# Last batch's tail: GpSimd takes over the variance step for the first three tiles, and the final tile is finished and stored in two halves from two queues

A Trainium2 kernel in raw Bass, reviewed for correctness before it was run.

## The reference

~~~python
import numpy as np
import jax
import jax.numpy as jnp
def _softmax(x, axis=-1):
    return jax.nn.softmax(x, axis=axis)
def _gelu(x):
    return jax.nn.gelu(x, approximate=True)
def _silu(x):
    return jax.nn.silu(x)
def _sigmoid(x):
    return jax.nn.sigmoid(x)
def _layernorm(x, axis=-1, eps=1e-05):
    m = jnp.mean(x, axis=axis, keepdims=True)
    v = jnp.var(x, axis=axis, keepdims=True)
    return (x - m) / jnp.sqrt(v + eps)
def _scatter_add(tgt, idx, src, axis=0):
    return tgt.at[idx].add(src)
def _segment_sum(src, seg, n):
    return jax.ops.segment_sum(src, seg, n)
kernel_name = 'mk_cond_seq_d1_seqx_r2_a484a7'
def setup_inputs(seed: int=0):
    np.random.seed(seed)
    _w = jnp.asarray
    def _rec_inputs():
        import jax
        import jax.numpy as jnp
        _rk = jax.random.key(seed)
        x = -7.109e-05 + 0.9999 * jax.random.normal(jax.random.fold_in(_rk, 1), (16, 512, 512), jnp.float32)
        _lenS = 512 - jax.random.randint(jax.random.fold_in(_rk, 7), (16,), 0, max(1, 512 // 4) + 1, jnp.int32)
        _lenS2 = 512 - jax.random.randint(jax.random.fold_in(_rk, 8), (16,), 0, max(1, 512 // 4) + 1, jnp.int32)
        itok_B_0_2 = jax.random.randint(jax.random.fold_in(_rk, 11), (16,), 0, 3, jnp.int32)
        return (x, itok_B_0_2)
    x, itok_B_0_2 = _rec_inputs()
    def _L0_cond_setup():
        import jax, jax.numpy as jnp
        import numpy as np
        H = 512
        EPS = 1e-05
        def _gelu(x):
            return jax.nn.gelu(x, approximate=False)
        key = jax.random.key(seed)
        ks = jax.random.split(key, 16)
        s = 1.0 / np.sqrt(H)
        inp = {'x': jax.random.normal(ks[0], (64, 512, H), dtype=jnp.float32), 'condition': jax.random.randint(ks[1], (64,), 0, 3), 'w1_nr': jax.random.normal(ks[2], (H, H), dtype=jnp.float32) * s, 'b1_nr': jnp.zeros((H,), dtype=jnp.float32), 'w2_nr': jax.random.normal(ks[3], (H, H), dtype=jnp.float32) * s, 'b2_nr': jnp.zeros((H,), dtype=jnp.float32), 'w1_tsr': jax.random.normal(ks[4], (H, H), dtype=jnp.float32) * s, 'b1_tsr': jnp.zeros((H,), dtype=jnp.float32), 'w2_tsr': jax.random.normal(ks[5], (H, H), dtype=jnp.float32) * s, 'b2_tsr': jnp.zeros((H,), dtype=jnp.float32), 'w1_sr': jax.random.normal(ks[6], (H, 2 * H), dtype=jnp.float32) * s, 'b1_sr': jnp.zeros((2 * H,), dtype=jnp.float32), 'w2_sr': jax.random.normal(ks[7], (2 * H, H), dtype=jnp.float32) * (1.0 / np.sqrt(2 * H)), 'b2_sr': jnp.zeros((H,), dtype=jnp.float32), 'w3_sr': jax.random.normal(ks[8], (H, H), dtype=jnp.float32) * s, 'b3_sr': jnp.zeros((H,), dtype=jnp.float32), 'gamma': jnp.ones((H,), dtype=jnp.float32), 'beta': jnp.zeros((H,), dtype=jnp.float32)}
        return inp
    _L0_cond_all = _L0_cond_setup()
    _L0_cond_in = {k: v for k, v in _L0_cond_all.items() if k in ('w1_nr', 'b1_nr', 'w2_nr', 'b2_nr', 'w1_tsr', 'b1_tsr', 'w2_tsr', 'b2_tsr', 'w1_sr', 'b1_sr', 'w2_sr', 'b2_sr', 'w3_sr', 'b3_sr', 'gamma', 'beta')}
    del _L0_cond_all
    return {'x': x, 'itok_B_0_2': itok_B_0_2, 'L0_cond_w1_nr': _L0_cond_in['w1_nr'], 'L0_cond_b1_nr': _L0_cond_in['b1_nr'], 'L0_cond_w2_nr': _L0_cond_in['w2_nr'], 'L0_cond_b2_nr': _L0_cond_in['b2_nr'], 'L0_cond_w1_tsr': _L0_cond_in['w1_tsr'], 'L0_cond_b1_tsr': _L0_cond_in['b1_tsr'], 'L0_cond_w2_tsr': _L0_cond_in['w2_tsr'], 'L0_cond_b2_tsr': _L0_cond_in['b2_tsr'], 'L0_cond_w1_sr': _L0_cond_in['w1_sr'], 'L0_cond_b1_sr': _L0_cond_in['b1_sr'], 'L0_cond_w2_sr': _L0_cond_in['w2_sr'], 'L0_cond_b2_sr': _L0_cond_in['b2_sr'], 'L0_cond_w3_sr': _L0_cond_in['w3_sr'], 'L0_cond_b3_sr': _L0_cond_in['b3_sr'], 'L0_cond_gamma': _L0_cond_in['gamma'], 'L0_cond_beta': _L0_cond_in['beta']}
def reference(x, itok_B_0_2, L0_cond_w1_nr, L0_cond_b1_nr, L0_cond_w2_nr, L0_cond_b2_nr, L0_cond_w1_tsr, L0_cond_b1_tsr, L0_cond_w2_tsr, L0_cond_b2_tsr, L0_cond_w1_sr, L0_cond_b1_sr, L0_cond_w2_sr, L0_cond_b2_sr, L0_cond_w3_sr, L0_cond_b3_sr, L0_cond_gamma, L0_cond_beta):
    import jax
    import jax.numpy as jnp
    def _L0_cond_ref(x, condition, w1_nr, b1_nr, w2_nr, b2_nr, w1_tsr, b1_tsr, w2_tsr, b2_tsr, w1_sr, b1_sr, w2_sr, b2_sr, w3_sr, b3_sr, gamma, beta):
        import jax, jax.numpy as jnp
        import numpy as np
        H = 512
        EPS = 1e-05
        def _gelu(x):
            return jax.nn.gelu(x, approximate=False)
        out_nr = _gelu(jnp.einsum('bth,hk->btk', x, w1_nr) + b1_nr)
        out_nr = jnp.einsum('bth,hk->btk', out_nr, w2_nr) + b2_nr
        out_tsr = _gelu(jnp.einsum('bth,hk->btk', x, w1_tsr) + b1_tsr)
        out_tsr = jnp.einsum('bth,hk->btk', out_tsr, w2_tsr) + b2_tsr
        h = _gelu(jnp.einsum('bth,hk->btk', x, w1_sr) + b1_sr)
        h = _gelu(jnp.einsum('bth,hk->btk', h, w2_sr) + b2_sr)
        out_sr = jnp.einsum('bth,hk->btk', h, w3_sr) + b3_sr
        c = condition[:, None, None]
        out = jnp.where(c == 0, out_nr, jnp.where(c == 1, out_tsr, jnp.where(c == 2, out_sr, jnp.zeros_like(x))))
        y = x + out
        mu = jnp.mean(y, axis=-1, keepdims=True)
        var = jnp.mean((y - mu) ** 2, axis=-1, keepdims=True)
        return (y - mu) * jax.lax.rsqrt(var + EPS) * gamma + beta
    x = _L0_cond_ref(x, itok_B_0_2, L0_cond_w1_nr, L0_cond_b1_nr, L0_cond_w2_nr, L0_cond_b2_nr, L0_cond_w1_tsr, L0_cond_b1_tsr, L0_cond_w2_tsr, L0_cond_b2_tsr, L0_cond_w1_sr, L0_cond_b1_sr, L0_cond_w2_sr, L0_cond_b2_sr, L0_cond_w3_sr, L0_cond_b3_sr, L0_cond_gamma, L0_cond_beta)
    return x
_drawn_inputs = setup_inputs
def setup_inputs(seed=0):
    import zlib
    import numpy as np
    out = dict(_drawn_inputs(seed))
    spreads = {'L0_cond_b1_nr': (0.0, 0.1),
     'L0_cond_b2_nr': (0.0, 0.1),
     'L0_cond_b1_tsr': (0.0, 0.332),
     'L0_cond_b2_tsr': (0.0, 0.1),
     'L0_cond_b1_sr': (0.0, 0.319),
     'L0_cond_b2_sr': (0.0, 0.1),
     'L0_cond_b3_sr': (0.0, 0.1),
     'L0_cond_gamma': (1.0, 0.2),
     'L0_cond_beta': (0.0, 0.1)}
    factors = {}
    for name, (base, spread) in spreads.items():
        noise = np.random.default_rng([zlib.crc32(name.encode()), seed]).standard_normal(out[name].shape)
        drawn = base * np.exp(spread * noise) if base else spread * noise
        out[name] = jnp.asarray(drawn.astype(out[name].dtype))
    for name, factor in factors.items():
        out[name] = (out[name] * factor).astype(out[name].dtype)
    return out
~~~

## The kernel before

This version passed the check below.

~~~python
from contextlib import ExitStack
import concourse.bass as bass
from concourse import mybir
P = 128
NBATCH = 16
T = 512
H = 512
HC = H // P
TT = T // P
EPS = 1e-5
NR, TSR, SR, NONE = 0, 1, 2, 3
W1, W2, W3 = {NR: 0, SR: 8, TSR: 28}, {NR: 4, SR: 16, TSR: 32}, {SR: 24}
N_WCHUNK = 36
PAIRS = {"nr": (0, 4), "sr1": (4, 4), "sr2": (8, 4), "sr3": (12, 2), "tsr": (14, 4)}
B1, B2 = {NR: 0, TSR: 4, SR: 8}, {SR: 16}
N_BCOL = 20
R_GAMMA, R_BETA, N_ROW = 3, 4, 5
POOL_FIRST = [("sr1", 0), ("sr1", 1)]
POOL_SR = [("sr2", 0), ("sr1", 2), ("sr1", 3), ("sr2", 1), ("sr2", 2), ("sr2", 3), ("sr3", 0), ("sr3", 1)]
POOL_TSR = [("tsr", n) for n in range(4)]
POOL_ALL = POOL_SR + POOL_TSR
ORDER = ([(0, 0), (0, 1), (1, 0), (1, 1), (2, 0), (3, 0), (2, 1), (3, 1)] +
         [(j, t) for t in (2, 3) for j in range(4)])
ORDER_SR = [(j, t) for j in range(2) for t in range(TT)] + [(j, t) for t in range(TT) for j in (2, 3)]
FINISHED_BY_OTHERS_END = 3
N_WARM, N_WARM_SHORT = 9, 14
def conditional_mlp(nc, x, x_t, cond, weights, bias_cols, rows, out):
    fp32, fp32r, i32 = mybir.dt.float32, mybir.dt.float32r, mybir.dt.int32
    ALU, ACT = mybir.AluOpType, mybir.ActivationFunctionType
    ctx = ExitStack()
    with ctx:
        def sb(name, shape, dt=fp32):
            return ctx.enter_context(nc.sbuf_tensor(name, shape, dt))
        def sem(name):
            return ctx.enter_context(nc.semaphore(name))
        w_place = (nc.sbuf_base + 31) // 32 * 32
        sb("w_slab", [P, N_WCHUNK, H])
        w_raw = nc.alloc_sbuf_tensor_at("w_raw", [P, N_WCHUNK, H], fp32, offset=w_place)
        w_lo = nc.alloc_sbuf_tensor_at("w_lo", [P, N_WCHUNK, H], fp32r, offset=w_place)
        w_hi = sb("w_hi", [P, N_WCHUNK, H], fp32r)
        stage = sb("stage", [P, 2, 2, T])
        x_hi = sb("x_hi", [P, HC, T], fp32r)
        x_lo = sb("x_lo", [P, HC, T], fp32r)
        g_hi = sb("g_hi", [P, 4, T], fp32r)
        g_lo = sb("g_lo", [P, 4, T], fp32r)
        y = sb("y", [P, TT, H])
        row = sb("row", [P, N_ROW, H])
        bcol = sb("bcol", [P, N_BCOL])
        cond_sb = sb("cond_sb", [1, NBATCH + 1], i32)
        bn = sb("bn", [P, TT, 6])
        mv = sb("mv", [P, TT, 2])
        var_eps = sb("var_eps", [P, TT])
        rstd = sb("rstd", [P, TT])
        power = sb("power", [P, TT])
        unused = sb("unused", [1, 1])
        bank = [ctx.enter_context(nc.psum_tensor(f"bank{i}", [P, 512], fp32)) for i in range(8)]
        g_hi32 = g_hi[:, :, :].bitcast(fp32)
        ones = nc.const_aps.tensor(1.0, [P, 512], mybir.dt.bfloat16)
        x_hi32 = x_hi[:, :, :].bitcast(fp32)
        w_hi32 = w_hi[:, :, :].bitcast(fp32)
        s_cond, s_pad = sem("s_cond"), sem("s_pad")
        s_const = sem("s_const")
        s_rows = sem("s_rows")
        s_power = sem("s_power")
        s_x_piece = [sem(f"s_x_piece{c}") for c in range(2)]
        s_w_piece = [sem(f"s_w_piece{c}") for c in range(2)]
        s_loaded = {(g, n): sem(f"s_loaded_{g}_{n}") for g, (_, count) in PAIRS.items()
                    for n in range(1 if g == "nr" else 0, count)}
        s_full = [sem(f"s_full{f}") for f in range(2)]
        s_stage = [sem(f"s_stage{f}") for f in range(2)]
        s_hi = sem("s_hi")
        s_first, s_first_w, s_nr = sem("s_first"), sem("s_first_w"), sem("s_nr")
        s_split = {g: sem(f"s_split_{g}") for g in ("sr1", "sr2", "sr3", "tsr")}
        s_x01, s_x23 = sem("s_x01"), sem("s_x23")
        s_h, s_g, s_gs = sem("s_h"), sem("s_g"), sem("s_gs")
        s_y, s_acc = sem("s_y"), sem("s_acc")
        s_row = [sem(f"s_x_row{t}") for t in range(TT)]
        s_xb, s_ev, s_bn, s_mv = sem("s_xb"), sem("s_ev"), sem("s_bn"), sem("s_mv")
        s_moments, s_var = sem("s_moments"), sem("s_var")
        s_own = sem("s_own")
        s_rstd, s_rstd_end = sem("s_rstd"), sem("s_rstd_end")
        s_v, s_v_end = sem("s_v"), sem("s_v_end")
        s_n = sem("s_n")
        s_fin, s_fin_end = sem("s_fin"), sem("s_fin_end")
        s_out = [sem(f"s_out{t}") for t in range(TT)]
        def take(eng, s, n=1):
            eng.wait_ge(s, n)
            eng.sem_inc(s, -n)
        def dispatch(eng, c, body):
            with eng.If_cmp(c, NR, "IS_EQ"):
                body(NR)
            with eng.Else():
                with eng.If_cmp(c, SR, "IS_EQ"):
                    body(SR)
                with eng.Else():
                    with eng.If_cmp(c, TSR, "IS_EQ"):
                        body(TSR)
                    with eng.Else():
                        body(NONE)
        def first_condition(eng):
            eng.wait_ge(s_cond, 16)
            eng.wait_ge(s_pad, 1)
            c = eng.alloc_register(f"condition_{eng.engine.name}")
            eng.reg_load(c, cond_sb[0:1, 0:1])
            return c
        def batch(eng, c, b, step):
            def read_next():
                nxt = cond_sb[0:1, b + 1:b + 2] if isinstance(b, int) else cond_sb[0:1, bass.ds(b + 1, 1)]
                eng.reg_load(c, nxt)
            dispatch(eng, c, lambda kind: step(kind, read_next))
        def n_hidden(kind):
            return {NR: 4, TSR: 4, SR: 8, NONE: 0}[kind]
        def hidden_bank(kind, j):
            if kind != SR:
                return j
            return (3, 2)[j] if j < 2 else 4 + (j - 2) % 4
        def pair(item):
            group, n = item
            first = 2 * (PAIRS[group][0] + n)
            return slice(first, first + 2)
        block = ctx.enter_context(nc.Block())
        @block.sync
        def _(eng):
            x_rows = x.rearrange("b (p c) h -> b p c h", c=TT)
            out_rows = out.rearrange("b (p c) h -> b p c h", c=TT)
            x_halves = x_t.rearrange("b f p n -> (b f) p n")
            def load_pair(item):
                group, n = item
                eng.dma_start(w_raw[:, pair(item), :], weights[PAIRS[group][0] + n].rearrange("p (c n) -> p c n", c=2)
                              ).then_inc(s_loaded[item], 16)
            def tile_of(dram, b, t):
                return dram[bass.ds(b, 1), :, t, :].rearrange("a p h -> p (a h)")
            def store(b, t, finished=s_fin):
                take(eng, finished)
                eng.dma_start(tile_of(out_rows, b, t), y[:, t, :]).then_inc(s_out[t], 16)
            def load_row(b, t):
                eng.dma_start(y[:, t, :], tile_of(x_rows, b, t)).then_inc(s_row[t], 16)
            def load_x(half, f):
                eng.dma_start(stage[:, f, :, :], half.rearrange("p (c n) -> p c n", c=2)).then_inc(s_full[f], 16)
            for c in range(2):
                n = slice(c * T, c * T + T)
                eng.dma_start(stage[:, 0, c, :], x_halves[0][:, n]).then_inc(s_x_piece[c], 16)
                eng.dma_start(w_raw[:, c, :], weights[0][:, n]).then_inc(s_w_piece[c], 16)
            load_x(x_halves[1], 1)
            load_pair(("nr", 1))
            eng.dma_start(bcol[:, :], bias_cols).then_inc(s_const, 16)
            for item in [("nr", 2), ("nr", 3)] + POOL_FIRST:
                load_pair(item)
            eng.dma_start(row[:, :, :].rearrange("p r h -> p (r h)"), rows.rearrange("r h -> (r h)").partition_broadcast(P)
                          ).then_inc(s_rows, 16)
            for f in range(2):
                take(eng, s_stage[f])
                load_x(x_halves[2 + f], f)
            for t in range(TT):
                load_row(0, t)
            landed = POOL_FIRST + POOL_ALL
            for item in POOL_ALL:
                eng.wait_ge(s_loaded[landed[landed.index(item) - 2]], 16)
                load_pair(item)
            def step(b, last=False):
                if not last:
                    for f in range(2):
                        take(eng, s_stage[f])
                        load_x(x_halves[bass.ds(b * 2 + (2 + f), 1), :, :].rearrange("a p n -> p (a n)"), f)
                def reload(t):
                    take(eng, s_out[t], 16)
                    load_row(b, t)
                for t in range(TT):
                    store(b - 1, t)
                    if t >= 2:
                        reload(t - 2)
                reload(2)
                reload(3)
            with eng.Fori(1, NBATCH - 1) as b:
                step(b)
            step(NBATCH - 1, True)
            for t in range(TT):
                store(NBATCH - 1, t, s_fin if t < FINISHED_BY_OTHERS_END else s_fin_end)
            for t in range(TT):
                take(eng, s_out[t], 16)
        @block.tensor
        def _(eng):
            def product(dst, a_hi, a_lo, b_hi, b_lo, first, final):
                eng.matmul(dst, a_hi, b_hi, start=first, stop=False)
                eng.matmul(dst, a_hi, b_lo, start=False, stop=False)
                return eng.matmul(dst, a_lo, b_hi, start=False, stop=final)
            def layer1(kind, j):
                dst, n = bank[hidden_bank(kind, j)][:, :], bass.ts(j % HC, P)
                for c in range(HC):
                    w = W1[kind] + HC * (j // HC) + c
                    sums = product(dst, w_hi[:, w, n], w_lo[:, w, n], x_hi[:, c, :], x_lo[:, c, :], c == 0, c == HC - 1)
                sums.then_inc(s_h, 1)
            def layer2_sr(j, i):
                w, n = W2[SR] + j, bass.ts(i, P)
                return product(bank[i][:, :], w_hi[:, w, n], w_lo[:, w, n], g_hi[:, j % 4, :], g_lo[:, j % 4, :], j == 0, j == 7)
            def last_layer(w, order, claim):
                seen = 0
                for j, t in order:
                    if j == seen:
                        take(eng, s_gs)
                        seen += 1
                    if claim and j == 0:
                        take(eng, s_acc)
                    n = bass.ts(t, P)
                    sums = product(bank[4 + t][:, :], g_hi[:, j, n], g_lo[:, j, n], w_hi[:, w + j, :], w_lo[:, w + j, :],
                                   j == 0, j == HC - 1)
                    if j == HC - 1:
                        sums.then_inc(s_y, 1)
            def x_taken(f):
                eng.sem_inc(s_stage[f], 1)
            def part(j, c, which):
                dst, n, w = bank[j][:, :], bass.ts(j, P), W1[NR] + c
                a, b = (w_lo if which == 2 else w_hi), (x_lo if which == 1 else x_hi)
                return eng.matmul(dst, a[:, w, n], b[:, c, :], start=c == 0 and which == 0, stop=c == HC - 1 and which == 2)
            def step(kind, read_next):
                if kind == NR:
                    take(eng, s_x01, 1)
                    for c in range(2):
                        eng.wait_ge(s_first, c + 1)
                        eng.wait_ge(s_first_w, c + 1)
                        for which in range(3):
                            if which == 1:
                                if c == 0:
                                    eng.wait_ge(s_nr, 1)
                                else:
                                    take(eng, s_x01, 1)
                                    x_taken(0)
                            if which == 2:
                                eng.wait_ge(s_nr, 2 + c)
                            for j in range(HC):
                                part(j, c, which)
                        if c == 0:
                            read_next()
                    take(eng, s_x23, 1)
                    for c in (2, 3):
                        if c == 3:
                            take(eng, s_x23, 1)
                            x_taken(1)
                        eng.wait_ge(s_first, 3 + c)
                        if c == 2:
                            eng.wait_ge(s_nr, 4)
                        for j in range(2):
                            part(j, c, 0)
                            part(j, c, 1)
                        eng.wait_ge(s_nr, 3 + c)
                        for j in range(2):
                            sums = part(j, c, 2)
                            if c == 3:
                                sums.then_inc(s_h, 1)
                    for j in (2, 3):
                        for c in (2, 3):
                            for which in range(3):
                                sums = part(j, c, which)
                        sums.then_inc(s_h, 1)
                    eng.wait_ge(s_nr, 8)
                    last_layer(W2[kind], ORDER, claim=True)
                    return
                take(eng, s_x01, 2)
                x_taken(0)
                take(eng, s_x23, 2)
                x_taken(1)
                if kind == NONE:
                    read_next()
                    return
                if kind == TSR:
                    eng.wait_ge(s_split["tsr"], 4)
                    for j in range(HC):
                        layer1(kind, j)
                        if j == 0:
                            read_next()
                    last_layer(W2[kind], ORDER, claim=True)
                    return
                eng.wait_ge(s_split["sr1"], 2)
                for j in range(4):
                    if j >= 2:
                        take(eng, s_acc)
                    layer1(kind, j)
                    if j == 0:
                        read_next()
                for first in (0, 2, 4):
                    eng.wait_ge(s_split["sr2"], first // 2 + 1)
                    for j in (first, first + 1):
                        if j != 1:
                            take(eng, s_gs)
                        for i in range(HC):
                            if j == 0 and i == 2:
                                take(eng, s_gs)
                            layer2_sr(j, i)
                    if first < 4:
                        for j in (first + 4, first + 5):
                            if j < 6:
                                take(eng, s_acc)
                            eng.wait_ge(s_split["sr1"], 4)
                            layer1(kind, j)
                eng.wait_ge(s_split["sr2"], 4)
                take(eng, s_gs, 2)
                for i in range(HC):
                    layer2_sr(6, i)
                    layer2_sr(7, i).then_inc(s_h, 1)
                eng.wait_ge(s_split["sr3"], 2)
                last_layer(W3[SR], ORDER_SR, claim=False)
            for _ in range(N_WARM):
                eng.matmul(bank[7][:, :], ones[:, 0:P], ones, start=True, stop=True)
            for _ in range(N_WARM_SHORT):
                eng.matmul(bank[7][:, 0:P], ones[:, 0:P], ones[:, 0:P], start=True, stop=True)
            eng.sem_inc(s_acc, 4)
            eng.sem_inc(s_x01, 1)
            eng.sem_inc(s_x23, 1)
            cond_of = first_condition(eng)
            def kinds(b):
                def read_next():
                    eng.reg_load(cond_of, cond_sb[0:1, bass.ds(b + 1, 1)])
                def body(kind):
                    with nc.body(f"tensor_kind_{kind}", valid_engines=[eng.engine]):
                        ahead = eng.mark_branch_hint_location()
                        step(kind, read_next)
                        eng.br("tensor_kinds_end").branch_hint(ahead)
                def test(kind, otherwise):
                    eng.br_cmp(cond_of, kind, on_true=f"tensor_kind_{kind}", on_false=otherwise, comp_op="IS_EQ")
                test(NR, "tensor_not_nr")
                body(NR)
                with nc.body("tensor_not_nr", valid_engines=[eng.engine]):
                    test(SR, "tensor_not_sr")
                body(SR)
                with nc.body("tensor_not_sr", valid_engines=[eng.engine]):
                    test(TSR, f"tensor_kind_{NONE}")
                body(TSR)
                body(NONE)
                nc.switch_bb("tensor_kinds_end")
            with eng.Fori(0, NBATCH) as b:
                kinds(b)
        @block.scalar
        def _(eng):
            def gelu(psum, slot, col, landed=1):
                if landed:
                    take(eng, s_h, landed)
                b = bcol[:, col:col + 1]
                eng.activation(g_hi[:, slot, :], psum, ACT.Gelu, bias=b)
                eng.activation(psum, psum, ACT.Gelu, bias=b).then_inc(s_g, 1)
            def split_x(f):
                take(eng, s_full[f], 16)
                eng.copy(x_hi[:, 2 * f:2 * f + 2, :], stage[:, f, :, :]).then_inc(s_hi, 1)
            def body(kind, read_next, last):
                read_next()
                for j in range(n_hidden(kind)):
                    gelu(bank[hidden_bank(kind, j)][:, :], j % 4, B1[kind] + j)
                if kind == SR:
                    for i in range(HC):
                        gelu(bank[i][:, :], i, B2[SR] + i, (1, 1, 2, 0)[i])
                if not last:
                    split_x(0)
                    split_x(1)
                for t in range(FINISHED_BY_OTHERS_END if last else TT):
                    take(eng, s_v)
                    if kind != NONE:
                        eng.sem_inc(s_acc, 1)
                    take(eng, s_rstd)
                    eng.activation(y[:, t, :], y[:, t, :], ACT.Copy, scale=rstd[:, t:t + 1]).then_inc(s_n, 1)
            eng.dma_start(cond_sb[:, 0:NBATCH], cond.rearrange("(a b) -> a b", a=1)).then_inc(s_cond, 16)
            eng.wait_ge(s_power, 1)
            eng.activation(unused[0:1, :], power[0:1, 0:1], ACT.Gelu)
            def hi(dst, src, landed):
                eng.wait_ge(landed, 16)
                eng.copy(dst, src).then_inc(s_first, 1)
            for c in range(2):
                hi(x_hi[:, c, :], stage[:, 0, c, :], s_x_piece[c])
            for c in (2, 3):
                hi(x_hi[:, c, :], stage[:, 1, c - 2, :], s_full[1])
            eng.sem_inc(s_full[1], -16)
            for c in (2, 3):
                hi(w_hi[:, c, :], w_raw[:, c, :], s_loaded["nr", 1])
            for n in (2, 3):
                hi(w_hi[:, pair(("nr", n)), :], w_raw[:, pair(("nr", n)), :], s_loaded["nr", n])
            eng.wait_ge(s_const, 16)
            cond_of = first_condition(eng)
            with eng.Fori(0, NBATCH - 1) as b:
                batch(eng, cond_of, b, lambda kind, read_next: body(kind, read_next, False))
            batch(eng, cond_of, NBATCH - 1, lambda kind, read_next: body(kind, read_next, True))
        @block.vector
        def _(eng):
            def lo_chunk(psum, slot):
                take(eng, s_g)
                eng.tensor_tensor(g_lo[:, slot, :], psum, g_hi32[:, slot, :], ALU.subtract).then_inc(s_gs, 1)
            def split_x(f, done, n):
                c = slice(2 * f, 2 * f + 2)
                take(eng, s_hi)
                eng.tensor_tensor(x_lo[:, c, :], stage[:, f, :, :], x_hi32[:, c, :], ALU.subtract).then_inc(done, n)
            def made_in(kind, t):
                return y[:, t, :] if kind == NONE else bank[4 + t][:, :]
            def residual(kind, t):
                take(eng, s_xb)
                if kind != NONE:
                    take(eng, s_y)
                    eng.tensor_tensor(bank[4 + t][:, :], bank[4 + t][:, :], y[:, t, :], ALU.add).then_inc(s_ev, 1)
            def stats(kind, t):
                if kind != NONE:
                    take(eng, s_ev)
                eng.bn_stats(bn[:, t, :], made_in(kind, t)).then_inc(s_bn, 1)
            def moments(kind, t):
                take(eng, s_bn)
                eng.bn_aggr(mv[:, t, :], bn[:, t, :]).then_inc(s_mv, 1)
            def centre(kind, t, done=s_v):
                eng.scalar_tensor_tensor(out=y[:, t, :], in0=made_in(kind, t), scalar=mv[:, t, 0:1], in1=row[:, R_GAMMA, :],
                                         op0=ALU.subtract, op1=ALU.mult).then_inc(done, 1)
            def variance(t):
                take(eng, s_mv)
                eng.tensor_scalar(var_eps[:, t:t + 1], mv[:, t:t + 1, 1], EPS, None, ALU.add).then_inc(s_var, 1)
            def finish(kind, t):
                take(eng, s_v_end)
                take(eng, s_rstd_end)
                eng.scalar_tensor_tensor(out=y[:, t, :], in0=y[:, t, :], scalar=rstd[:, t:t + 1], in1=row[:, R_BETA, :],
                                         op0=ALU.mult, op1=ALU.add).then_inc(s_fin_end, 1)
            def hidden(kind):
                for j in range(n_hidden(kind)):
                    lo_chunk(bank[hidden_bank(kind, j)][:, :], j % 4)
                if kind == SR:
                    for i in range(HC):
                        lo_chunk(bank[i][:, :], i)
            def body(kind, read_next):
                read_next()
                hidden(kind)
                split_x(0, s_x01, 2)
                split_x(1, s_x23, 2)
                eng.wait_ge(s_rows, 16)
                for t in range(0, TT, 2):
                    residual(kind, t)
                    residual(kind, t + 1)
                    stats(kind, t)
                    stats(kind, t + 1)
                    moments(kind, t)
                    moments(kind, t + 1)
                    take(eng, s_mv, 2)
                    eng.sem_inc(s_moments, 2)
                    centre(kind, t)
                    centre(kind, t + 1)
            def body_end(kind, read_next):
                hidden(kind)
                residual(kind, 0)
                stats(kind, 0)
                residual(kind, 1)
                moments(kind, 0)
                stats(kind, 1)
                variance(0)
                centre(kind, 0)
                moments(kind, 1)
                residual(kind, 2)
                variance(1)
                centre(kind, 1)
                stats(kind, 2)
                moments(kind, 2)
                variance(2)
                centre(kind, 2)
                residual(kind, 3)
                stats(kind, 3)
                moments(kind, 3)
                variance(3)
                centre(kind, 3, s_v_end)
                finish(kind, 3)
            eng.memset(cond_sb[0:1, NBATCH:NBATCH + 1], 0).then_inc(s_pad, 1)
            def lo(dst, raw, hi32, n_first, done):
                if n_first:
                    eng.wait_ge(s_first, n_first)
                eng.tensor_tensor(dst, raw, hi32, ALU.subtract).then_inc(done, 1)
            def x_low(c, n_first, done):
                lo(x_lo[:, c, :], stage[:, c // 2, c % 2, :], x_hi32[:, c, :], n_first, done)
            def w_low(c, n_first):
                lo(w_lo[:, c, :], w_raw[:, c, :], w_hi32[:, c, :], n_first, s_nr)
            for c in range(2):
                eng.wait_ge(s_w_piece[c], 16)
                eng.tensor_copy(w_hi[:, c, :], w_raw[:, c, :]).then_inc(s_first_w, 1)
                x_low(c, c + 1, (s_nr, s_x01)[c])
                eng.wait_ge(s_first_w, c + 1)
                w_low(c, 0)
            x_low(2, 3, s_nr)
            x_low(3, 4, s_x23)
            w_low(2, 5)
            w_low(3, 6)
            for n in (2, 3):
                w_low(pair(("nr", n)), 5 + n)
            cond_of = first_condition(eng)
            with eng.Fori(0, NBATCH - 1) as b:
                batch(eng, cond_of, b, body)
            batch(eng, cond_of, NBATCH - 1, body_end)
        @block.gpsimd
        def _(eng):
            def split_hi(item):
                c = pair(item)
                eng.wait_ge(s_loaded[item], 16)
                eng.tensor_scalar(w_hi[:, c, :], w_raw[:, c, :], 1.0, 0.0, ALU.mult, ALU.add).then_inc(s_own, 1)
            def split_lo(item):
                c = pair(item)
                take(eng, s_own)
                eng.tensor_tensor(w_lo[:, c, :], w_raw[:, c, :], w_hi32[:, c, :], ALU.subtract).then_inc(s_split[item[0]], 1)
            def split(item):
                split_hi(item)
                split_lo(item)
            def add_bias(kind):
                for t in range(TT):
                    take(eng, s_row[t], 16)
                    if kind == NONE:
                        eng.sem_inc(s_xb, 1)
                    else:
                        eng.tensor_tensor(y[:, t, :], y[:, t, :], row[:, kind, :], ALU.add).then_inc(s_xb, 1)
            def deviations(t, n):
                take(eng, s_moments, n)
                eng.tensor_scalar(var_eps[:, t:t + n], mv[:, t:t + n, 1], EPS, None, ALU.add).then_inc(s_var, n)
                take(eng, s_var, n)
                eng.tensor_tensor(rstd[:, t:t + n], var_eps[:, t:t + n], power[:, t:t + n], ALU.pow).then_inc(s_rstd, n)
            def deviation_end(t, done=s_rstd):
                take(eng, s_var)
                eng.tensor_tensor(rstd[:, t:t + 1], var_eps[:, t:t + 1], power[:, t:t + 1], ALU.pow).then_inc(done, 1)
            def shift(t):
                take(eng, s_n)
                eng.tensor_tensor(y[:, t, :], y[:, t, :], row[:, R_BETA, :], ALU.add).then_inc(s_fin, 1)
            def deviations_of_all():
                for t in (0, 2):
                    deviations(t, 2)
            def shift_all():
                for t in range(TT):
                    shift(t)
            def bias(kind, read_next):
                read_next()
                add_bias(kind)
            def bias_end(kind, read_next):
                add_bias(kind)
            eng.memset(power[:, :], -0.5).then_inc(s_power, 1)
            eng.wait_ge(s_power, 1)
            for item in POOL_FIRST:
                split(item)
            eng.wait_ge(s_rows, 16)
            cond_of = first_condition(eng)
            cond_of_0 = eng.alloc_register("first_condition_Pool")
            eng.reg_load(cond_of_0, cond_sb[0:1, 0:1])
            def first(kind, read_next):
                read_next()
                add_bias(kind)
                if kind == NR:
                    deviations(0, 2)
                    split_hi(POOL_SR[0])
                    deviations(2, 2)
                    split_lo(POOL_SR[0])
                    for item in POOL_SR[1:6]:
                        split(item)
                    shift_all()
                    for item in POOL_SR[6:]:
                        split(item)
                elif kind == SR:
                    for item in POOL_SR:
                        split(item)
                    deviations_of_all()
                    shift_all()
                elif kind == TSR:
                    for item in POOL_TSR:
                        split(item)
                    deviations_of_all()
                    shift_all()
                    for item in POOL_SR:
                        split(item)
                else:
                    deviations_of_all()
                    shift_all()
                    for item in POOL_SR:
                        split(item)
            batch(eng, cond_of, 0, first)
            batch(eng, cond_of, 1, bias)
            with eng.If_cmp(cond_of_0, TSR, "IS_NE"):
                for item in POOL_TSR:
                    split(item)
            with eng.Fori(2, NBATCH - 1) as b:
                deviations_of_all()
                shift_all()
                batch(eng, cond_of, b, bias)
            deviations_of_all()
            shift_all()
            batch(eng, cond_of, NBATCH - 1, bias_end)
            deviation_end(0)
            deviation_end(1)
            shift(0)
            deviation_end(2)
            shift(1)
            shift(2)
            deviation_end(3, s_rstd_end)
def kernel(x, itok_B_0_2, L0_cond_w1_nr, L0_cond_b1_nr, L0_cond_w2_nr, L0_cond_b2_nr, L0_cond_w1_tsr, L0_cond_b1_tsr,
           L0_cond_w2_tsr, L0_cond_b2_tsr, L0_cond_w1_sr, L0_cond_b1_sr, L0_cond_w2_sr, L0_cond_b2_sr, L0_cond_w3_sr,
           L0_cond_b3_sr, L0_cond_gamma, L0_cond_beta):
    import numpy as np
    import concourse.bacc as bacc
    from concourse.bass_utils import run_bass_kernel_spmd
    x = np.ascontiguousarray(x)
    def by_column(w):
        h, n = w.shape
        return np.asarray(w).reshape(P, HC, n // H, H).transpose(1, 2, 0, 3).reshape(-1, P, H)
    def by_half(w):
        h, n = w.shape
        return np.asarray(w).reshape(P, HC, n // H, H).transpose(2, 1, 0, 3).reshape(-1, P, H)
    def by_chunk(w):
        return np.asarray(w).reshape(-1, P, H)
    chunks = np.concatenate([
        by_column(L0_cond_w1_nr), by_chunk(L0_cond_w2_nr), by_half(L0_cond_w1_sr), by_chunk(L0_cond_w2_sr),
        by_chunk(L0_cond_w3_sr), by_column(L0_cond_w1_tsr), by_chunk(L0_cond_w2_tsr)])
    arrays = {
        "x": x,
        "x_t": np.ascontiguousarray(
            x.reshape(NBATCH, P, TT, P, HC).transpose(0, 4, 3, 2, 1).reshape(NBATCH, 2, 2, P, T).transpose(0, 1, 3, 2, 4)
        ).reshape(NBATCH, 2, P, 2 * T),
        "cond": np.ascontiguousarray(itok_B_0_2),
        "weights": np.ascontiguousarray(chunks.reshape(N_WCHUNK // 2, 2, P, H).transpose(0, 2, 1, 3)).reshape(-1, P, 2 * H),
        "bias_cols": np.ascontiguousarray(np.concatenate([
            np.asarray(L0_cond_b1_nr), np.asarray(L0_cond_b1_tsr), np.asarray(L0_cond_b1_sr), np.asarray(L0_cond_b2_sr)]).reshape(N_BCOL, P).T),
        "rows": np.stack([np.asarray(a) for a in (L0_cond_b2_nr, L0_cond_b2_tsr, L0_cond_b3_sr, L0_cond_gamma, L0_cond_beta)]),
    }
    nc = bacc.Bacc("TRN2", target_bir_lowering=False, num_devices=1)
    args = [nc.dram_tensor(n, a.shape, mybir.dt.from_np(a.dtype), kind="ExternalInput").ap() for n, a in arrays.items()]
    out = nc.dram_tensor("out", x.shape, mybir.dt.float32, kind="ExternalOutput").ap()
    conditional_mlp(nc, *args, out)
    result = run_bass_kernel_spmd(nc, [arrays], core_ids=[0])
    return result.results[0]["out"]
~~~

## The change

The change shortens the tail after the last batch. For tiles 0 to 2, Vector no longer issues the `EPS` addition. It signals `s_moments` and goes straight on to centring, while GpSimd does the addition and the power through the existing `deviations` helper. Tile 3 keeps its short path on Vector, but is now finished in two 256-column halves, each with its own semaphore. Sync stores the first half and Scalar the second, so the first store overlaps the second half's arithmetic.

~~~diff
--- before.py
+++ after.py
@@ -21,9 +21,9 @@
 POOL_ALL = POOL_SR + POOL_TSR
 ORDER = ([(0, 0), (0, 1), (1, 0), (1, 1), (2, 0), (3, 0), (2, 1), (3, 1)] +
          [(j, t) for t in (2, 3) for j in range(4)])
 ORDER_SR = [(j, t) for j in range(2) for t in range(TT)] + [(j, t) for t in range(TT) for j in (2, 3)]
-FINISHED_BY_OTHERS_END = 3
+FINISHED_BY_OTHERS_END = TT - 1
 N_WARM, N_WARM_SHORT = 9, 14
 def conditional_mlp(nc, x, x_t, cond, weights, bias_cols, rows, out):
     fp32, fp32r, i32 = mybir.dt.float32, mybir.dt.float32r, mybir.dt.int32
     ALU, ACT = mybir.AluOpType, mybir.ActivationFunctionType
@@ -80,9 +80,9 @@
         s_own = sem("s_own")
         s_rstd, s_rstd_end = sem("s_rstd"), sem("s_rstd_end")
         s_v, s_v_end = sem("s_v"), sem("s_v_end")
         s_n = sem("s_n")
-        s_fin, s_fin_end = sem("s_fin"), sem("s_fin_end")
+        s_fin, s_fin_end = sem("s_fin"), [sem(f"s_fin_end{h}") for h in range(2)]
         s_out = [sem(f"s_out{t}") for t in range(TT)]
         def take(eng, s, n=1):
             eng.wait_ge(s, n)
             eng.sem_inc(s, -n)
@@ -117,8 +117,11 @@
         def pair(item):
             group, n = item
             first = 2 * (PAIRS[group][0] + n)
             return slice(first, first + 2)
+        halves = [slice(0, H // 2), slice(H // 2, H)]
+        out_end = [out.rearrange("b (p c) h -> b p c h", c=TT)[NBATCH - 1, :, TT - 1, h] for h in halves]
+        y_end = [y[:, TT - 1, h] for h in halves]
         block = ctx.enter_context(nc.Block())
         @block.sync
         def _(eng):
             x_rows = x.rearrange("b (p c) h -> b p c h", c=TT)
@@ -129,10 +132,10 @@
                 eng.dma_start(w_raw[:, pair(item), :], weights[PAIRS[group][0] + n].rearrange("p (c n) -> p c n", c=2)
                               ).then_inc(s_loaded[item], 16)
             def tile_of(dram, b, t):
                 return dram[bass.ds(b, 1), :, t, :].rearrange("a p h -> p (a h)")
-            def store(b, t, finished=s_fin):
-                take(eng, finished)
+            def store(b, t):
+                take(eng, s_fin)
                 eng.dma_start(tile_of(out_rows, b, t), y[:, t, :]).then_inc(s_out[t], 16)
             def load_row(b, t):
                 eng.dma_start(y[:, t, :], tile_of(x_rows, b, t)).then_inc(s_row[t], 16)
             def load_x(half, f):
@@ -173,12 +176,14 @@
                 reload(3)
             with eng.Fori(1, NBATCH - 1) as b:
                 step(b)
             step(NBATCH - 1, True)
+            for t in range(TT - 1):
+                store(NBATCH - 1, t)
+            take(eng, s_fin_end[0])
+            eng.dma_start(out_end[0], y_end[0]).then_inc(s_out[TT - 1], 16)
             for t in range(TT):
-                store(NBATCH - 1, t, s_fin if t < FINISHED_BY_OTHERS_END else s_fin_end)
-            for t in range(TT):
-                take(eng, s_out[t], 16)
+                take(eng, s_out[t], 32 if t == TT - 1 else 16)
         @block.tensor
         def _(eng):
             def product(dst, a_hi, a_lo, b_hi, b_lo, first, final):
                 eng.matmul(dst, a_hi, b_hi, start=first, stop=False)
@@ -375,8 +380,10 @@
             cond_of = first_condition(eng)
             with eng.Fori(0, NBATCH - 1) as b:
                 batch(eng, cond_of, b, lambda kind, read_next: body(kind, read_next, False))
             batch(eng, cond_of, NBATCH - 1, lambda kind, read_next: body(kind, read_next, True))
+            take(eng, s_fin_end[1])
+            eng.dma_start(out_end[1], y_end[1]).then_inc(s_out[TT - 1], 16)
         @block.vector
         def _(eng):
             def lo_chunk(psum, slot):
                 take(eng, s_g)
@@ -404,13 +411,14 @@
                                          op0=ALU.subtract, op1=ALU.mult).then_inc(done, 1)
             def variance(t):
                 take(eng, s_mv)
                 eng.tensor_scalar(var_eps[:, t:t + 1], mv[:, t:t + 1, 1], EPS, None, ALU.add).then_inc(s_var, 1)
-            def finish(kind, t):
+            def finish(t):
                 take(eng, s_v_end)
                 take(eng, s_rstd_end)
-                eng.scalar_tensor_tensor(out=y[:, t, :], in0=y[:, t, :], scalar=rstd[:, t:t + 1], in1=row[:, R_BETA, :],
-                                         op0=ALU.mult, op1=ALU.add).then_inc(s_fin_end, 1)
+                for h in range(2):
+                    eng.scalar_tensor_tensor(out=y_end[h], in0=y_end[h], scalar=rstd[:, t:t + 1], in1=row[:, R_BETA, halves[h]],
+                                             op0=ALU.mult, op1=ALU.add).then_inc(s_fin_end[h], 1)
             def hidden(kind):
                 for j in range(n_hidden(kind)):
                     lo_chunk(bank[hidden_bank(kind, j)][:, :], j % 4)
                 if kind == SR:
@@ -432,31 +440,32 @@
                     take(eng, s_mv, 2)
                     eng.sem_inc(s_moments, 2)
                     centre(kind, t)
                     centre(kind, t + 1)
+            def centre_end(kind, t):
+                take(eng, s_mv)
+                eng.sem_inc(s_moments, 1)
+                centre(kind, t)
             def body_end(kind, read_next):
                 hidden(kind)
                 residual(kind, 0)
                 stats(kind, 0)
                 residual(kind, 1)
                 moments(kind, 0)
                 stats(kind, 1)
-                variance(0)
-                centre(kind, 0)
+                centre_end(kind, 0)
                 moments(kind, 1)
                 residual(kind, 2)
-                variance(1)
-                centre(kind, 1)
+                centre_end(kind, 1)
                 stats(kind, 2)
                 moments(kind, 2)
-                variance(2)
-                centre(kind, 2)
+                centre_end(kind, 2)
                 residual(kind, 3)
                 stats(kind, 3)
                 moments(kind, 3)
                 variance(3)
                 centre(kind, 3, s_v_end)
-                finish(kind, 3)
+                finish(TT - 1)
             eng.memset(cond_sb[0:1, NBATCH:NBATCH + 1], 0).then_inc(s_pad, 1)
             def lo(dst, raw, hi32, n_first, done):
                 if n_first:
                     eng.wait_ge(s_first, n_first)
@@ -505,11 +514,8 @@
                 take(eng, s_moments, n)
                 eng.tensor_scalar(var_eps[:, t:t + n], mv[:, t:t + n, 1], EPS, None, ALU.add).then_inc(s_var, n)
                 take(eng, s_var, n)
                 eng.tensor_tensor(rstd[:, t:t + n], var_eps[:, t:t + n], power[:, t:t + n], ALU.pow).then_inc(s_rstd, n)
-            def deviation_end(t, done=s_rstd):
-                take(eng, s_var)
-                eng.tensor_tensor(rstd[:, t:t + 1], var_eps[:, t:t + 1], power[:, t:t + 1], ALU.pow).then_inc(done, 1)
             def shift(t):
                 take(eng, s_n)
                 eng.tensor_tensor(y[:, t, :], y[:, t, :], row[:, R_BETA, :], ALU.add).then_inc(s_fin, 1)
             def deviations_of_all():
@@ -572,15 +578,16 @@
                 batch(eng, cond_of, b, bias)
             deviations_of_all()
             shift_all()
             batch(eng, cond_of, NBATCH - 1, bias_end)
-            deviation_end(0)
-            deviation_end(1)
+            deviations(0, 1)
+            deviations(1, 1)
             shift(0)
-            deviation_end(2)
+            deviations(2, 1)
             shift(1)
             shift(2)
-            deviation_end(3, s_rstd_end)
+            take(eng, s_var)
+            eng.tensor_tensor(rstd[:, TT - 1:TT], var_eps[:, TT - 1:TT], power[:, TT - 1:TT], ALU.pow).then_inc(s_rstd_end, 1)
 def kernel(x, itok_B_0_2, L0_cond_w1_nr, L0_cond_b1_nr, L0_cond_w2_nr, L0_cond_b2_nr, L0_cond_w1_tsr, L0_cond_b1_tsr,
            L0_cond_w2_tsr, L0_cond_b2_tsr, L0_cond_w1_sr, L0_cond_b1_sr, L0_cond_w2_sr, L0_cond_b2_sr, L0_cond_w3_sr,
            L0_cond_b3_sr, L0_cond_gamma, L0_cond_beta):
     import numpy as np
~~~

## The check

The check is the build for the chip, then a run in the instruction-level simulator with its race detector on. The run must end, and the outputs must be finite and agree with the reference within bounds. The ways it can end:

A. it passes
B. a data race: two accesses to the same memory (SBUF, PSUM or DRAM) that nothing orders, a PSUM bank conflict among them
C. a semaphore race: a wait that different increments can meet, or an increment or clear that is not ordered with a wait and can change what the wait sees
D. deadlock or hang: instructions wait on each other for ever, whether the build finds the cycle, the simulator stops, or the run times out
E. NaN or inf turns up in an output or on the way
F. wrong values: finite, but they differ from the reference by more than the check allows
G. a read of memory that was never written or still holds another tile's data, or an access out of bounds
H. the build refuses the kernel: no space, an operand or instruction that the hardware rules do not allow, or a check of the builder such as low-precision accumulation
I. the chip stops the program with an error

## The review, before the run

**`s_var` in the last batch (least trust).** Before the change, all four last-batch increments came from Vector's `variance(t)`, and GpSimd only took them. Now two engines increment the semaphore.
- GpSimd runs `deviations(0, 1)`, `deviations(1, 1)` and `deviations(2, 1)`. Each issues `tensor_scalar(var_eps...)...then_inc(s_var, n)` and then `take(eng, s_var, n)`, so that its own write is complete before `ALU.pow` reads it.
- Vector still runs `variance(3)`, which also ends in `.then_inc(s_var, 1)`.

The totals balance: 3 + 1 increments against four takes of 1. The identity of the increments is the problem. Something would have to hold `variance(3)` back at least until GpSimd's own increment in `deviations(2, 1)` has landed.

After `centre_end(kind, 2)`, Vector does `residual(3)`, `stats(3)`, `moments(3)` and `variance(3)`. Its waits are:
- `s_xb`, which GpSimd gave in `bias_end`, before any of these deviations;
- `s_y` from Tensor;
- its own `s_ev`, `s_bn` and `s_mv`.

Tensor's `s_acc` claims for this batch were granted by Scalar in the previous batch. None of these passes through GpSimd's last-batch deviations.

GpSimd can meanwhile sit in `shift(0)`, waiting for `s_n`, before it reaches `deviations(2, 1)`. If `variance(3)` lands first, `s_var` is already 1. The wait then passes while `var_eps[:, 2:3]` is still being written, and the power may read an old value. The last `take(eng, s_var)` then consumes GpSimd's own late increment.

The usual timing may hide this, because tile 3's matmuls come after tile 2's. Nothing enforces it, and the same holds against `deviations(0, 1)` and `deviations(1, 1)`. The wait can be met by either of two unordered increments.

The steady loop is safe. There only GpSimd increments `s_var`, and the last batch's Vector work is ordered behind batch 14's deviations through `s_xb`.

**`s_moments`.** Only Vector increments it, 1 per tile in program order, after `take(eng, s_mv)`. GpSimd takes 1 three times. Batch 14's pairs are consumed before the `s_xb` that starts batch 15. Safe.

**`s_mv`, `mv`.** There are four `bn_aggr` increments, three takes in `centre_end` and one in `variance(3)`. Each `centre` follows the take of its own tile. Safe.

**`s_rstd`, `s_rstd_end`, `s_v`, `s_v_end`.** Three of each go to Scalar and one of each to Vector's `finish`. Counts match.

**`s_fin_end[h]`.** One Vector increment and one taker each: Sync for half 0, Scalar for half 1. Each DMA follows completion of its own half. The halves of `y` and of `out` are disjoint.

**`s_out[3]`.** Two stores add 16 each, and Sync waits for 32, so both must complete. Batch 14's 16 was removed before `load_row(15, 3)`. That load leads through `s_row[3]`, `s_xb` and `finish` to Scalar's store, so the earlier clear is ordered before it.

**`s_fin`.** Three shifts and three stores. `FINISHED_BY_OTHERS_END` is still 3.

**Deadlock.** Between `centre_end(2)` and `finish`, Vector waits for GpSimd only at `s_xb`, which GpSimd gives in `bias_end`, before its deviations. Scalar issues its last store after its three normalisations, and GpSimd's last power needs those normalisations, through the three shifts before it, and `variance(3)`. No cycle.

**Shapes and numerics.** `out_end` and `y_end` are both [128, 256], and `row[:, R_BETA, halves[h]]` matches. The in-place `scalar_tensor_tensor` uses the same slice for input and output. The arithmetic is unchanged. Scalar already issues a DMA for `cond_sb`.

A: 15%, B: 7%, C: 72%, D: 2%, E: 0.5%, F: 2%, G: 0.5%, H: 1%, I: 0%

Forecast: C

## The result

The version failed with a semaphore race.

~~~text
SemaphoreRace: DVE (I-1904) increments semaphore 154:s_var from 0 to 1 and is not ordered after Pool (I-2616)'s wait for it >= 1, which can be met by Pool (I-2614) (incremented it to 1) and also by this update: on hardware the wait may pass after either.
~~~

## The repair

A later version passed the same check. Against the failing version:

~~~diff
--- before.py
+++ after.py
@@ -76,7 +76,7 @@
         s_y, s_acc = sem("s_y"), sem("s_acc")
         s_row = [sem(f"s_x_row{t}") for t in range(TT)]
         s_xb, s_ev, s_bn, s_mv = sem("s_xb"), sem("s_ev"), sem("s_bn"), sem("s_mv")
-        s_moments, s_var = sem("s_moments"), sem("s_var")
+        s_moments, s_var, s_var_end = sem("s_moments"), sem("s_var"), sem("s_var_end")
         s_own = sem("s_own")
         s_rstd, s_rstd_end = sem("s_rstd"), sem("s_rstd_end")
         s_v, s_v_end = sem("s_v"), sem("s_v_end")
@@ -411,7 +411,7 @@
                                          op0=ALU.subtract, op1=ALU.mult).then_inc(done, 1)
             def variance(t):
                 take(eng, s_mv)
-                eng.tensor_scalar(var_eps[:, t:t + 1], mv[:, t:t + 1, 1], EPS, None, ALU.add).then_inc(s_var, 1)
+                eng.tensor_scalar(var_eps[:, t:t + 1], mv[:, t:t + 1, 1], EPS, None, ALU.add).then_inc(s_var_end, 1)
             def finish(t):
                 take(eng, s_v_end)
                 take(eng, s_rstd_end)
@@ -585,7 +585,7 @@
             deviations(2, 1)
             shift(1)
             shift(2)
-            take(eng, s_var)
+            take(eng, s_var_end)
             eng.tensor_tensor(rstd[:, TT - 1:TT], var_eps[:, TT - 1:TT], power[:, TT - 1:TT], ALU.pow).then_inc(s_rstd_end, 1)
 def kernel(x, itok_B_0_2, L0_cond_w1_nr, L0_cond_b1_nr, L0_cond_w2_nr, L0_cond_b2_nr, L0_cond_w1_tsr, L0_cond_b1_tsr,
            L0_cond_w2_tsr, L0_cond_b2_tsr, L0_cond_w1_sr, L0_cond_b1_sr, L0_cond_w2_sr, L0_cond_b2_sr, L0_cond_w3_sr,
~~~

## Which parts matter

Each of these was run through the same check:

- only the part of the repair at lines 79 to 79 (from `s_moments, s_var = sem("s_moments"), sem("s_var")`) of the failing version: failed with a semaphore race, as before
- the repair without its part at lines 414 to 414 (from `eng.tensor_scalar(var_eps[:, t:t + 1], mv[:, t:t + 1, 1], EPS, None, A`) of the failing version: failed with a semaphore race, as before
- the repair without its part at lines 588 to 588 (from `take(eng, s_var)`) of the failing version: deadlocked ("DeadlockException: Deadlock detected! / simulate(): machine quiescent with 5 timeline(s) still parked — deadlock: /   core 0 I-1283: parked on SemWait { wait: SyncWait { sync_type: semaphore, id: 164, ant_name: Some("s_fin_end1"), wait_mode: sem_ge_imm, wait_value: Some(1), wait_reg: None }, receive_overhead_ns: 4 }")

## Why

**The fault.** In the failing version, `s_var` is incremented by two engines in the last batch.

- GpSimd runs `deviations(0, 1)`, `deviations(1, 1)` and `deviations(2, 1)`. Each ends its addition with `.then_inc(s_var, n)` and then does `take(eng, s_var, n)`, to know that its own write of `var_eps` is complete before the power reads it.
- Vector's `variance(3)` still ends in `.then_inc(s_var, 1)`. GpSimd's last `take(eng, s_var)` is meant for that increment.

The counts balance: four increments of 1 and four takes of 1. What is missing is an order between `variance(3)` and GpSimd's three earlier waits.

After `centre_end(kind, 2)`, Vector waits only on `s_xb`, `s_y`, `s_ev`, `s_bn` and `s_mv` before `variance(3)`. GpSimd gave the last batch's `s_xb` in `bias_end`, which stands before all three `deviations` calls. The other four come from Tensor or from Vector itself. Vector therefore reaches `variance(3)` without learning whether GpSimd has passed any of those waits.

**The message.** The only Vector code that increments `s_var` is `variance`, now called only with t = 3, so `DVE (I-1904)` is a copy of that instruction. The tool says it moved the semaphore "from 0 to 1", and that Pool's wait at I-2616 had Pool's own I-2614 as its source. This fits a simulated run in which GpSimd had already taken its own increment. The objection is that "this update" could equally have met the wait.

Had Vector's increment come first, a wait in `deviations` could pass while GpSimd's own addition was unfinished. The final take would still require the fourth increment, so only a power inside `deviations` would lose its guard.

**Why the version before passed.** There, all four last-batch increments were Vector's, in Vector's program order. GpSimd's earlier uses of `s_var` were behind it through `s_xb`. Moving tiles 0 to 2 to `deviations` while tile 3 stayed with `variance` created the mixture.

**The repair.** It gives Vector's increment its own semaphore, `s_var_end`. `s_var` is then incremented and taken only by GpSimd. `s_var_end` has one increment and one take. Each wait has one possible source, so this is a cure and not a silenced check.

The runs of parts show what each line does:

- The declaration alone fails with the same race. It only supplies the name.
- Without the change in `variance`, Vector still increments `s_var`, and the same race is reported.
- Without the change to the final take, the run deadlocks. GpSimd's last `take(eng, s_var)` stands before the power that increments `s_rstd_end`. Vector's `finish` takes `s_rstd_end` before it increments `s_fin_end[h]`, and Scalar's `take(eng, s_fin_end[1])` comes last. `s_var` now gets three increments for four takes, so GpSimd stops, then Vector, then Scalar. The printed parked wait is the one on `s_fin_end1`.

The two-half finish, the two stores, the 32 on `s_out[TT - 1]` and the use of `s_moments` are untouched by the repair and not at fault.

**Not settled.** The message does not say which of the three `deviations` calls holds I-2616. Nothing shows a run in which the increments arrived in the harmful order.

## On a chip

The code gives the wait two possible sources on a chip too, so GpSimd may start the power before its own addition has signalled completion, and a stale `var_eps` would scale a tile's rows by an old deviation. Whether the values would go wrong is not shown: the Trainium skill's GPSIMD page reports stale reads when a different core wrote the partitions, while here each core reads the partitions it wrote itself. The page says that a core starts its next instruction as soon as it finishes its share of the one before; it does not say whether the writes of that share have landed by then.

## The review in hindsight

The review was right in cause and letter. The deciding step was to go beyond "The totals balance" and ask which increment meets which wait, then list every wait on Vector's path to `variance(3)` and find none that depends on the last batch's `deviations`. It also kept the passing version apart by noting that all its last-batch increments came from Vector.

One claim was left unexamined. "the power may read an old value" does not ask whether a GpSimd core's read of its own partitions can overtake that core's earlier write. This does not change the letter, since the race lies in the wait itself.

## What to carry to other kernels

When part of a sequence moves from one engine to another, list the incrementing engines of every semaphore it used. Equal totals are not enough: for each `wait_ge`, name the increment or increments meant to meet it and show that no other increment can stand in for them, as when it is ordered outside that wait, or after the ones meant for it, as one engine's compute increments are by its program order. If a second engine's increment is neither meant for the wait nor ordered in one of these ways, one remedy is a semaphore of its own, with its increment and its take changed together; here, changing only the increment turned the race into a deadlock.
